# DeepFM kernel: part of the embedding lookups fetched row by row from the sync queue, with the code and table loads moved to the scalar queue

A Trainium2 kernel in raw Bass, reviewed for correctness before it was run.

## The reference

~~~python
import numpy as np
import jax
import jax.numpy as jnp
def _softmax(x, axis=-1):
    return jax.nn.softmax(x, axis=axis)
def _gelu(x):
    return jax.nn.gelu(x, approximate=True)
def _silu(x):
    return jax.nn.silu(x)
def _sigmoid(x):
    return jax.nn.sigmoid(x)
def _layernorm(x, axis=-1, eps=1e-05):
    m = jnp.mean(x, axis=axis, keepdims=True)
    v = jnp.var(x, axis=axis, keepdims=True)
    return (x - m) / jnp.sqrt(v + eps)
def _scatter_add(tgt, idx, src, axis=0):
    return tgt.at[idx].add(src)
def _segment_sum(src, seg, n):
    return jax.ops.segment_sum(src, seg, n)
kernel_name = 'mk_rec_standalone_d1_rec_r8_114307'
def setup_inputs(seed: int=0):
    np.random.seed(seed)
    _w = jnp.asarray
    def _rec_inputs():
        import jax
        import jax.numpy as jnp
        _rk = jax.random.key(seed)
        r_ds_input = -0.00338568 + 1.0005 * jax.random.normal(jax.random.fold_in(_rk, 1), (2048, 13), jnp.float32)
        r_sp_input = jnp.stack([jax.random.randint(jax.random.fold_in(jax.random.fold_in(_rk, 2), 0), (2048,), 2, 12500, jnp.int32), jax.random.randint(jax.random.fold_in(jax.random.fold_in(_rk, 2), 1), (2048,), 1, 99999, jnp.int32), jax.random.randint(jax.random.fold_in(jax.random.fold_in(_rk, 2), 2), (2048,), 0, 12500, jnp.int32), jax.random.randint(jax.random.fold_in(jax.random.fold_in(_rk, 2), 3), (2048,), 5, 12500, jnp.int32), jax.random.randint(jax.random.fold_in(jax.random.fold_in(_rk, 2), 4), (2048,), 20, 99993, jnp.int32), jax.random.randint(jax.random.fold_in(jax.random.fold_in(_rk, 2), 5), (2048,), 0, 99993, jnp.int32), jax.random.randint(jax.random.fold_in(jax.random.fold_in(_rk, 2), 6), (2048,), 2, 99999, jnp.int32), jax.random.randint(jax.random.fold_in(jax.random.fold_in(_rk, 2), 7), (2048,), 2, 99995, jnp.int32), jax.random.randint(jax.random.fold_in(jax.random.fold_in(_rk, 2), 8), (2048,), 0, 99999, jnp.int32), jax.random.randint(jax.random.fold_in(jax.random.fold_in(_rk, 2), 9), (2048,), 2, 99986, jnp.int32), jax.random.randint(jax.random.fold_in(jax.random.fold_in(_rk, 2), 10), (2048,), 4, 99999, jnp.int32), jax.random.randint(jax.random.fold_in(jax.random.fold_in(_rk, 2), 11), (2048,), 15, 99999, jnp.int32), jax.random.randint(jax.random.fold_in(jax.random.fold_in(_rk, 2), 12), (2048,), 0, 99989, jnp.int32), jax.random.randint(jax.random.fold_in(jax.random.fold_in(_rk, 2), 13), (2048,), 5, 99990, jnp.int32), jax.random.randint(jax.random.fold_in(jax.random.fold_in(_rk, 2), 14), (2048,), 2, 99996, jnp.int32), jax.random.randint(jax.random.fold_in(jax.random.fold_in(_rk, 2), 15), (2048,), 3, 99994, jnp.int32), jax.random.randint(jax.random.fold_in(jax.random.fold_in(_rk, 2), 16), (2048,), 0, 99998, jnp.int32), jax.random.randint(jax.random.fold_in(jax.random.fold_in(_rk, 2), 17), (2048,), 13, 99998, jnp.int32), jax.random.randint(jax.random.fold_in(jax.random.fold_in(_rk, 2), 18), (2048,), 10, 12498, jnp.int32), jax.random.randint(jax.random.fold_in(jax.random.fold_in(_rk, 2), 19), (2048,), 0, 99999, jnp.int32), jax.random.randint(jax.random.fold_in(jax.random.fold_in(_rk, 2), 20), (2048,), 0, 99995, jnp.int32), jax.random.randint(jax.random.fold_in(jax.random.fold_in(_rk, 2), 21), (2048,), 1, 99998, jnp.int32), jax.random.randint(jax.random.fold_in(jax.random.fold_in(_rk, 2), 22), (2048,), 1, 99997, jnp.int32), jax.random.randint(jax.random.fold_in(jax.random.fold_in(_rk, 2), 23), (2048,), 2, 99989, jnp.int32), jax.random.randint(jax.random.fold_in(jax.random.fold_in(_rk, 2), 24), (2048,), 6, 12500, jnp.int32), jax.random.randint(jax.random.fold_in(jax.random.fold_in(_rk, 2), 25), (2048,), 2, 99995, jnp.int32)], axis=1)
        return (r_ds_input, r_sp_input)
    r_ds_input, r_sp_input = _rec_inputs()
    def _L0_rec_setup():
        import jax, jax.numpy as jnp
        import numpy as np
        B = 2048
        DS_DIM = 13
        SP_DIM = 26
        NUM_CATS = 12500
        EMBED_DIM = 32
        HID = [256, 128]
        key = jax.random.key(seed)
        ks = jax.random.split(key, 12)
        ds_input = jax.random.normal(ks[0], (B, DS_DIM), dtype=jnp.float32)
        sp_input = jax.random.randint(ks[1], (B, SP_DIM), 0, NUM_CATS, dtype=jnp.int64)
        xav = float(np.sqrt(2.0 / (NUM_CATS + EMBED_DIM)))
        emb_tables = jax.random.normal(ks[2], (SP_DIM, NUM_CATS, EMBED_DIM), dtype=jnp.float32) * xav
        lin_tables = jax.random.normal(ks[3], (SP_DIM, NUM_CATS, 1), dtype=jnp.float32) * 0.02
        lin_w = jax.random.normal(ks[4], (1, DS_DIM), dtype=jnp.float32) * 0.1
        lin_b = jnp.zeros((1,), dtype=jnp.float32)
        d0 = EMBED_DIM + DS_DIM
        w1 = jax.random.normal(ks[5], (HID[0], d0), dtype=jnp.float32) * float(np.sqrt(1.0 / d0))
        b1 = jnp.zeros((HID[0],), dtype=jnp.float32)
        w2 = jax.random.normal(ks[6], (HID[1], HID[0]), dtype=jnp.float32) * float(np.sqrt(1.0 / HID[0]))
        b2 = jnp.zeros((HID[1],), dtype=jnp.float32)
        fw = jax.random.normal(ks[7], (1, HID[1]), dtype=jnp.float32) * float(np.sqrt(1.0 / HID[1]))
        fb = jnp.zeros((1,), dtype=jnp.float32)
        return {'ds_input': ds_input, 'sp_input': sp_input, 'emb_tables': emb_tables, 'lin_tables': lin_tables, 'lin_w': lin_w, 'lin_b': lin_b, 'w1': w1, 'b1': b1, 'w2': w2, 'b2': b2, 'fw': fw, 'fb': fb}
    _L0_rec_all = _L0_rec_setup()
    _L0_rec_in = {k: v for k, v in _L0_rec_all.items() if k in ('emb_tables', 'lin_tables', 'lin_w', 'lin_b', 'w1', 'b1', 'w2', 'b2', 'fw', 'fb')}
    del _L0_rec_all
    return {'r_ds_input': r_ds_input, 'r_sp_input': r_sp_input, 'L0_rec_emb_tables': _L0_rec_in['emb_tables'], 'L0_rec_lin_tables': _L0_rec_in['lin_tables'], 'L0_rec_lin_w': _L0_rec_in['lin_w'], 'L0_rec_lin_b': _L0_rec_in['lin_b'], 'L0_rec_w1': _L0_rec_in['w1'], 'L0_rec_b1': _L0_rec_in['b1'], 'L0_rec_w2': _L0_rec_in['w2'], 'L0_rec_b2': _L0_rec_in['b2'], 'L0_rec_fw': _L0_rec_in['fw'], 'L0_rec_fb': _L0_rec_in['fb']}
def reference(r_ds_input, r_sp_input, L0_rec_emb_tables, L0_rec_lin_tables, L0_rec_lin_w, L0_rec_lin_b, L0_rec_w1, L0_rec_b1, L0_rec_w2, L0_rec_b2, L0_rec_fw, L0_rec_fb):
    import jax
    import jax.numpy as jnp
    def _L0_rec_ref(ds_input, sp_input, emb_tables, lin_tables, lin_w, lin_b, w1, b1, w2, b2, fw, fb):
        import jax, jax.numpy as jnp
        import numpy as np
        B = 2048
        DS_DIM = 13
        SP_DIM = 26
        NUM_CATS = 12500
        EMBED_DIM = 32
        HID = [256, 128]
        F = emb_tables.shape[0]
        fidx = jnp.arange(F)[None, :]
        sp_emb = emb_tables[fidx, sp_input]
        lin_vals = lin_tables[fidx, sp_input, 0]
        lin_output = ds_input @ lin_w.T + lin_b + jnp.sum(lin_vals, axis=1, keepdims=True)
        s = jnp.sum(sp_emb, axis=1)
        bi_pooled = 0.5 * (s * s - jnp.sum(sp_emb * sp_emb, axis=1))
        x = jnp.concatenate([bi_pooled, ds_input], axis=1)
        h = jax.nn.relu(x @ w1.T + b1)
        h = jax.nn.relu(h @ w2.T + b2)
        out = jax.nn.sigmoid(h @ fw.T + fb + lin_output)
        return out
    y = _L0_rec_ref(r_ds_input, r_sp_input, L0_rec_emb_tables, L0_rec_lin_tables, L0_rec_lin_w, L0_rec_lin_b, L0_rec_w1, L0_rec_b1, L0_rec_w2, L0_rec_b2, L0_rec_fw, L0_rec_fb)
    return y
_drawn_inputs = setup_inputs
def setup_inputs(seed=0):
    import zlib
    import numpy as np
    out = dict(_drawn_inputs(seed))
    spreads = {'L0_rec_b1': (0.0, 0.356), 'L0_rec_b2': (0.0, 0.1)}
    factors = {'L0_rec_emb_tables': 8.0}
    for name, (base, spread) in spreads.items():
        noise = np.random.default_rng([zlib.crc32(name.encode()), seed]).standard_normal(out[name].shape)
        drawn = base * np.exp(spread * noise) if base else spread * noise
        out[name] = jnp.asarray(drawn.astype(out[name].dtype))
    for name, factor in factors.items():
        out[name] = (out[name] * factor).astype(out[name].dtype)
    return out
~~~

## The kernel before

This version passed the check below.

Parts that the change does not touch are left out, as marked.

~~~python
import itertools
import concourse.bass as bass
from concourse import mybir
from contextlib import ExitStack
def build_deep_fm(nc, cats, dense_rows, dense_cols, first, sparse, cols, table, tabs, w1x, w2t, b2c, fwc, linw, out):
    fp32 = mybir.dt.float32
    bf16 = mybir.dt.bfloat16
    fp16 = mybir.dt.float16
    f32r = mybir.dt.float32r
    i32 = mybir.dt.int32
    ALU = mybir.AluOpType
    ACT = mybir.ActivationFunctionType
    AX = mybir.AxisListType
    P = 128
    X, B = w1x.shape[0], dense_rows.shape[1]
    TILES = B // P
    F = sparse.shape[1] // TILES
    ROWS = table.shape[0] // F
    CATS = cats
    APART_BY = (ROWS - CATS) // 127
    W = table.shape[1]
    E = W - 1
    H1 = w1x.shape[1]
    H2 = w2t.shape[1]
    HC = H1 // P
    MMF = tabs.shape[0]
    J, CHUNKS = 14, 7
    CS = J * W
    TW = CHUNKS * CS
    assert tabs.shape[2] == TW
    TB = 4
    N = TB * P
    BLOCKS = TILES // TB
    SUMMED = MMF - 1
    A0, B0 = 2 * TB, TILES - 2
    PEF = [MMF if A0 <= t < A0 + TB or t >= B0 else SUMMED for t in range(TILES)]
    CUT = [(1, 10), (2, 0), (2, 10), (3, 4), (3, 12), (4, 8), (5, 6), (6, 2)]
    FIELDS = [[f for f, c in CUT if t in (c, c + 1)] + list(range(PEF[t], F)) for t in range(TILES)]
    GF = [len(FIELDS[t]) for t in range(TILES)]
    GMAX = max(GF)
    SQ, SUM, BOTH = slice(0, E), slice(E, 2 * E), slice(E, E + W)
    LIN = slice(2 * E, 2 * E + 1)
    X_PAIRS, X_LIN, X_DENSE = slice(0, E), slice(E, W), slice(W, X)
    X_SQ, X_END, X_LAST_LIN = slice(2 * E, 3 * E), slice(0, 3 * E), slice(3 * E, 3 * E + 1)
    X_GAP = slice(E, 2 * E)
    V = E + W
    D = linw.shape[1]
    RING = 3
    SLOTS = 3 * CHUNKS
    R = MMF * TILES
    FIRST_ACT = 2
    SINGLE = 5
    def casts_until(f, k):
        return CHUNKS * f + (k + 1 if f < MMF - 1 else min(k, SINGLE) + 1)
    MUL, SHIFT = 293, 12
    assert all(h * MUL >> SHIFT == h // J for h in range(J * CHUNKS))
    JOBS = [(f, b * TB + 2 * ((f, b * TB) in CUT)) for f in range(SUMMED) for b in range(BLOCKS)] + [(SUMMED, A0), (SUMMED, B0)]
    NJ = len(JOBS)
    SIZE = [TB - 2 * ((f, t // TB * TB) in CUT or (f, t // TB * TB + 2) in CUT or t == B0) for f, t in JOBS]
    WHOLE = [sum(n == TB for n in SIZE[:j + 1]) for j in range(NJ)]
    PAIR = [sum(SIZE[:j]) // 2 for j in range(NJ)]
    PAIRS = sum(SIZE) // 2
    CANDS = 3
    DVE_GATES = [3, 2, 2, 2, 2] + [3] * (NJ - 9) + [2] * 4
    ACT_GATES = [CHUNKS - n for n in DVE_GATES]
    DVE_UNTIL = [sum(DVE_GATES[:j]) for j in range(NJ + 1)]
    ACT_UNTIL = [sum(ACT_GATES[:j]) for j in range(NJ + 1)]
    FIRST_OF = [min(j for j, (g, t) in enumerate(JOBS) if g == f) for f in range(MMF)]
    SUMMED_OF = [JOBS.index((SUMMED - 1, b * TB)) for b in range(BLOCKS)]
    PICKED_BY = [PAIR[j + 1] for j in SUMMED_OF]
    APART = [t for t in range(TILES) if PEF[t] > SUMMED]
    CHUNK_AT = {(FIRST_OF[f - 1] + c // 2, c % 2): [(f, c)] for f in range(1, MMF - 1) for c in range(CHUNKS)}
    CHUNK_AT[0, 1][:0] = CHUNK_AT.pop((0, 0))
    LAST_AT = {(FIRST_OF[MMF - 2] + c // 4, c % 4): c for c in range(SINGLE)}
    LAST_CAST = FIRST_OF[MMF - 2] + 2
    TILE_AT = {2 * t + 2 + (t + 1) // 4: t for t in range(TILES - 5)}
    TILE_AT[NJ - 7] = TILES - 5
    TILE_IN = {NJ - 4: TILES - 4, NJ - 3: TILES - 3}
    LAST = TILES - 1
    SPLIT = GF[LAST] - 5
    END_PARTS = [range(SPLIT, GF[LAST] - 2), range(GF[LAST] - 2, GF[LAST] - 1), range(GF[LAST] - 1, GF[LAST])]
    def gathered_until(t):
# ... lines 83 to 86 left out
    AT = {(0, 6): TURN, (1, 6): L1A, (2, 2): L1B, (3, 0): L2, (3, 5): L3}
    GROUPS = [range(0, TB), range(TB, 2 * TB), range(B0 - 2, B0), range(A0, A0 + TB), range(B0, B0 + 1), range(B0 + 1, TILES)]
    PAIR_G, A_G, E_G, F_G = range(2, 6)
    HIDDEN = {SUMMED_OF[0] + 2: 0, SUMMED_OF[1] + 2: 1}
    AT_A = {(2, 3): TURN, (2, 6): L1A, (3, 1): L1B, (3, 4): L2}
    HALVES = (0, 4)
    AHEAD = 400
    LET_OF = [[30, 30, 30, 440, 40, 40, 40, 340]] + [[137, 106] * n for n in SIZE[1:NJ - 4]] + [[140] * 8, [140] * 8, [140] * 8, [240] * 4]
    LET = [0] + list(itertools.accumulate(itertools.chain.from_iterable(LET_OF)))
# ... lines 96 to 99 left out
    COLS = [slice(g[0] % TB * P, g[-1] % TB * P + P) for g in GROUPS]
    SAMPLES = [slice(g[0] * P, g[-1] * P + P) for g in GROUPS]
    codes_dram = nc.dram_tensor("codes_dram", (R, P), fp16).ap()
    ctx = ExitStack()
    with ctx:
        def sb(name, shape, dt=fp32):
            return ctx.enter_context(nc.sbuf_tensor(name, shape, dt))
        def pb(name, shape, dt=fp32):
            return ctx.enter_context(nc.psum_tensor(name, shape, dt))
        def sem(name):
            return ctx.enter_context(nc.semaphore(name))
# ... lines 111 to 141 left out
        sub_work = sb("sub_work", [P, TILES * MMF], i32)
        sub_of = sb("sub_of", [P, TILES * MMF])
        sub_i = sb("sub_i", [P, J], i32)
        sub_id = sb("sub_id", [P, J])
        mask = sb("mask", [P, TILES, MMF, J], fp16)
        masked = [sb(f"masked{k}", [P, 2, CS]) for k in range(2)]
        picks = sb("picks", [P, TILES, MMF, W])
        pick_sq = sb("pick_sq", [P, TILES, MMF, E])
        pick_sums = sb("pick_sums", [P, TILES, V])
        last_picks = sb("last_picks", [P, len(APART), V])
        ident = sb("ident", [P, P])
        ident16 = sb("ident16", [P, P], fp16)
        x_and_y = sb("x_and_y", [3 * E + 1, B])
# ... lines 155 to 171 left out
        TOTAL = [bank_b, bank_b, bank_b, bank_a, bank_b, bank_b]
# ... lines 173 to 175 left out
        YP = [bank_b, bank_b, bank_b, end[1][:, 1, :], bank_a, bank_a]
# ... lines 177 to 205 left out
        half_matched = sem("half_matched")
        first_matched = sem("first_matched")
        dense_summed = sem("dense_summed")
        lin_added = sem("lin_added")
        gates_used = sem("gates_used")
        cut_cleared = sem("cut_cleared")
        picked = sem("picked")
        pick_summed = sem("pick_summed")
        picks_squared = sem("picks_squared")
        picks_reduced = sem("picks_reduced")
        last_squared = sem("last_squared")
        gathered = [sem(f"gathered{k}") for k in range(RING)]
        gathered_end = [sem(f"gathered_end{k}") for k in range(3)]
# ... lines 219 to 228 left out
        h2_made = sem("h2_made")
        y_done = sem("y_done")
        y_summed = sem("y_summed")
        y_made = sem("y_made")
        stored = [sem(f"stored{k}") for k in range(2)]
        block = ctx.enter_context(nc.Block(no_gpsimd_drain=True))
        @block.sync
        def _(sp):
            sp.dma_start(first_raw[:, :], first).then_inc(first_idx_in, 16)
            for c in range(CHUNKS):
                sp.dma_start(stage[:, c * CS:(c + 1) * CS], tabs[0, :, c * CS:(c + 1) * CS]).then_inc(first_in[c], 16)
                if c == 1:
                    sp.dma_start(col_raw[:, :], cols).then_inc(cols_in, 16)
            sp.dma_start(idx_raw[:, :], sparse).then_inc(idx_in, 16)
            sp.wait_ge(gaps_cleared, 2)
            sp.dma_start(xT[X_DENSE, :], dense_rows).then_inc(weights_in, 16)
            sp.dma_start(w1_sb[0:X, :], w1x).then_inc(weights_in, 16)
            sp.dma_start(w2_sb[:, :, :], w2t.rearrange("(c p) n -> p c n", p=P)).then_inc(weights_in, 16)
            sp.dma_start(b2_sb[:, :], b2c).then_inc(weights_in, 16)
            sp.dma_start(fw_sb[:, :], fwc).then_inc(weights_in, 16)
            sp.dma_start(linw_sb[:, :], linw).then_inc(weights_in, 16)
            sp.dma_start(dense_sb[:, :, :].rearrange("p t d -> p (t d)"), dense_cols).then_inc(weights_in, 16)
            sp.wait_ge(col_step, 8)
            sp.dma_start(codes_dram.rearrange("(r k) p -> r (k p)", k=2), col_code[:, :]).then_inc(codes_out, 16)
            sp.wait_ge(codes_out, 16)
            def load_codes(j):
                f, t = JOBS[j]
                src = codes_dram[f * TILES + t:f * TILES + t + SIZE[j], :].rearrange("t p -> (t p)")
                sp.dma_start(codes[j % 3][:, 0:SIZE[j] * P],
                             src.unsqueeze(0).broadcast_to([P, SIZE[j] * P])).then_inc(codes_in[j % 3], 16)
            for j in range(2, 4):
                load_codes(j)
            for f in range(1, MMF):
                sp.wait_ge(low_made, casts_until(f - 1, CHUNKS - 1))
                sp.dma_start(stage[:, :], tabs[f, :, :]).then_inc(stage_in, 16)
                for j in range(FIRST_OF[f - 1] + 4, min(FIRST_OF[f] + 4, NJ)):
                    sp.wait_ge(distance_made, ACT_UNTIL[j - 2])
                    if j > 4:
                        sp.wait_ge(key_copied, j - 4)
                    load_codes(j)
            for m in range(len(GROUPS)):
                sp.wait_ge(y_made, m + 1)
                sp.dma_start(out[SAMPLES[m], :].rearrange("n o -> o n"),
                             y_last if m == F_G else y[:, m % 2, COLS[m]]).then_inc(stored[m % 2], 16)
            sp.wait_ge(stored[0], 16 * 3)
            sp.wait_ge(stored[1], 16 * 3)
        @block.gpsimd
        def _(pool):
            pool.iota(field_base[:, :], pattern=[[ROWS, F]], base=0, channel_multiplier=0).then_inc(made_ids, 1)
            pool.iota(last_row_i[:, :], pattern=[[1, 1]], base=CATS - 1, channel_multiplier=APART_BY).then_inc(made_ids, 1)
            pool.iota(key_i[:, 0, :], pattern=[[P, CHUNKS]], base=0, channel_multiplier=1).then_inc(made_ids, 1)
            pool.iota(key_i[:, 1, :], pattern=[[-P, CHUNKS]], base=0, channel_multiplier=-1).then_inc(made_ids, 1)
# ... lines 281 to 305 left out
        def _(dve):
            def first_rows():
                nc.vector.tensor_scalar(first_wrap[:, :], first_raw[:, :], 0, CATS, ALU.is_lt, ALU.mult).then_inc(key_step, 1)
                dve.wait_ge(key_step, 2)
                nc.vector.scalar_tensor_tensor(first_wrap[:, :], first_raw[:, :], last_row[:, 0:1], first_wrap[:, :], ALU.min,
                                               ALU.add).then_inc(key_step, 1)
                dve.wait_ge(key_step, 3)
                nc.vector.scalar_tensor_tensor(row_idx[:, 0:F], first_wrap[:, 0:F], 0, field_base[:, :], ALU.max,
                                               ALU.add).then_inc(idx_set, 1)
                nc.vector.tensor_scalar(key_cat[:, :], first_wrap[:, F:], 0, CATS - 1, ALU.max, ALU.min).then_inc(key_step, 1)
                dve.wait_ge(key_step, 4)
                nc.vector.tensor_scalar(key_hi[:, :], key_cat[:, :], 7, None, ALU.arith_shift_right).then_inc(key_step, 1)
                nc.vector.tensor_scalar(key_lo[:, :], key_cat[:, :], P - 1, None, ALU.bitwise_and).then_inc(key_step, 1)
                dve.wait_ge(key_step, 6)
                nc.vector.tensor_scalar(key_hi[:, :], key_hi[:, :], MUL, None, ALU.mult).then_inc(key_step, 1)
                dve.wait_ge(key_step, 7)
                nc.vector.tensor_scalar(key_cat[:, :], key_hi[:, :], SHIFT, None, ALU.arith_shift_right).then_inc(key_step, 1)
                dve.wait_ge(key_step, 8)
                nc.vector.scalar_tensor_tensor(key_code[:, :], key_cat[:, :], P, key_lo[:, :], ALU.mult,
                                               ALU.add).then_inc(key_step, 1)
            def other_rows():
                wrap = masked[1][:, :, :].rearrange("p t m -> p (t m)")[:, 0:TILES * F]
                nc.vector.tensor_scalar(wrap, idx_raw[:, :], 0, CATS, ALU.is_lt, ALU.mult).then_inc(idx_step, 1)
                dve.wait_ge(idx_step, 1)
                nc.vector.scalar_tensor_tensor(idx_raw[:, :], idx_raw[:, :], last_row[:, 0:1], wrap, ALU.min,
                                               ALU.add).then_inc(idx_step, 1)
                dve.wait_ge(idx_step, 2)
                nc.vector.scalar_tensor_tensor(
                    row_idx[:, F:].rearrange("p (t f) -> p t f", f=F), idx_raw[:, F:].rearrange("p (t f) -> p t f", f=F),
                    0, field_base[:, :].unsqueeze(1).broadcast_to([P, TILES - 1, F]), ALU.max, ALU.add).then_inc(idx_set, 1)
            def find_codes(part):
                if part == 0:
                    dve.wait_ge(cols_in, 16)
                    nc.vector.tensor_scalar(col_wrap[:, :], col_raw[:, :], 0, CATS, ALU.is_lt, ALU.mult).then_inc(col_step, 1)
                    dve.wait_ge(col_step, 1)
                    nc.vector.scalar_tensor_tensor(col_wrap[:, :], col_raw[:, :], CATS - 1, col_wrap[:, :], ALU.min,
                                                   ALU.add).then_inc(col_step, 1)
                    dve.wait_ge(col_step, 2)
                    nc.vector.tensor_scalar(col_raw[:, :], col_wrap[:, :], 0, None, ALU.max).then_inc(col_step, 1)
                    dve.wait_ge(col_step, 3)
                    nc.vector.tensor_scalar(col_hi[:, :], col_raw[:, :], 7, None, ALU.arith_shift_right).then_inc(col_step, 1)
                else:
                    nc.vector.tensor_scalar(col_wrap[:, :], col_raw[:, :], P - 1, None, ALU.bitwise_and).then_inc(col_step, 1)
                    dve.wait_ge(col_step, 5)
                    nc.vector.tensor_scalar(col_hi[:, :], col_hi[:, :], MUL, None, ALU.mult).then_inc(col_step, 1)
                    dve.wait_ge(col_step, 6)
                    nc.vector.tensor_scalar(col_raw[:, :], col_hi[:, :], SHIFT, None, ALU.arith_shift_right).then_inc(col_step, 1)
                    dve.wait_ge(col_step, 7)
                    nc.vector.scalar_tensor_tensor(col_code[:, :], col_raw[:, :], P, col_wrap[:, :], ALU.mult,
                                                   ALU.add).then_inc(col_step, 1)
            def find_subs():
                nc.vector.tensor_scalar(sub_hi[:, :].rearrange("p (t f) -> p t f", f=MMF),
                                        idx_raw[:, :].rearrange("p (t f) -> p t f", f=F)[:, :, 0:MMF], 0, CATS - 1,
                                        ALU.max, ALU.min).then_inc(sub_step, 1)
                dve.wait_ge(sub_step, 1)
                nc.vector.tensor_scalar(sub_hi[:, :], sub_hi[:, :], 7, None, ALU.arith_shift_right).then_inc(sub_step, 1)
                dve.wait_ge(sub_step, 2)
                nc.vector.tensor_scalar(sub_work[:, :], sub_hi[:, :], MUL, None, ALU.mult).then_inc(sub_step, 1)
                dve.wait_ge(sub_step, 3)
                nc.vector.tensor_scalar(sub_work[:, :], sub_work[:, :], SHIFT, None,
                                        ALU.arith_shift_right).then_inc(sub_step, 1)
                dve.wait_ge(sub_step, 4)
                nc.vector.scalar_tensor_tensor(sub_of[:, :], sub_work[:, :], -J, sub_hi[:, :], ALU.mult,
# ... lines 369 to 376 left out
            def make_gates(j, k0, k1):
                if j < 2:
                    dve.wait_ge(key_spread, 2 * j + 1)
                else:
                    dve.wait_ge(key_copied, j - 1)
                for k in range(k0, k1):
                    g = j * CHUNKS + k
# ... lines 384 to 387 left out
            def low_piece(f, c0, c1):
                dve.wait_ge(high_made, casts_until(f, c1 - 1))
                nc.vector.tensor_tensor(low[f % 2][:, c0:c1, :].rearrange("p c m -> p (c m)"),
                                        stage[:, c0 * CS:c1 * CS],
                                        high[f % 2][:, c0:c1, :].rearrange("p c m -> p (c m)"),
                                        ALU.subtract).then_inc(low_made, 1)
            def low_chunk(f, c):
                dve.wait_ge(high_shown, (f - 1) * CHUNKS + c + 1)
                nc.vector.tensor_tensor(low[f % 2][:, c, :], stage[:, c * CS:(c + 1) * CS], bank_b[:, 0:CS],
                                        ALU.subtract).then_inc(low_made, 1)
            def pick(j, h):
                f, t = JOBS[j][0], JOBS[j][1] + 2 * h
# ... lines 400 to 406 left out
                dve.wait_ge(mask_made, t // TB + 1)
                nc.vector.tensor_tensor(masked[p % 2][:, :, :].rearrange("p t (s w) -> p t s w", w=W),
                                        cand[p % CANDS][:, :, 0:CS].rearrange("p t (s w) -> p t s w", w=W),
                                        mask[:, t:t + 2, f, :].unsqueeze(3).broadcast_to([P, 2, J, W]),
                                        ALU.mult).then_inc(picked, 1)
                dve.wait_ge(picked, p + 1)
                to = picks[:, t:t + 2, f, :]
                if f == SUMMED:
                    to = last_picks[:, APART.index(t):APART.index(t) + 2, BOTH]
                nc.vector.tensor_reduce(to, masked[p % 2][:, :, :].rearrange("p t (s w) -> p t w s", w=W),
                                        AX.X, ALU.add).then_inc(pick_summed, 1)
            def pick_last(i):
                p, t = PAIRS - 1, B0 + i
                if i == 0:
                    dve.wait_ge(first_matched, 1)
                else:
                    dve.wait_ge(gates_used, NJ * CHUNKS)
                dve.wait_ge(pick_summed, p - 1)
                nc.vector.tensor_tensor(masked[p % 2][:, i, :].rearrange("p (s w) -> p s w", w=W),
                                        cand[p % CANDS][:, i, 0:CS].rearrange("p (s w) -> p s w", w=W),
                                        mask[:, t, SUMMED, :].unsqueeze(2).broadcast_to([P, J, W]),
                                        ALU.mult).then_inc(picked, 1)
                dve.wait_ge(picked, p + 1 + i)
                nc.vector.tensor_reduce(last_picks[:, TB + i, BOTH], masked[p % 2][:, i, :].rearrange("p (s w) -> p w s", w=W),
                                        AX.X, ALU.add).then_inc(pick_summed, 1)
            def sum_dense():
                dve.wait_ge(weights_in, 16 * 7)
                nc.vector.tensor_tensor(dense_sb[:, :, :], dense_sb[:, :, :],
                                        linw_sb[:, :].unsqueeze(1).broadcast_to([P, TILES, D]),
                                        ALU.mult).then_inc(dense_summed, 1)
                dve.wait_ge(dense_summed, 1)
                nc.vector.tensor_reduce(dense_lin[:, :], dense_sb[:, :, :], AX.X, ALU.add).then_inc(dense_summed, 1)
            def sum_picks(b, i0, i1, parts):
                c = slice(b * TB + i0, b * TB + i1)
                dve.wait_ge(pick_summed, PICKED_BY[b])
                dve.wait_ge(reduced, 2 * min(b * TB + TB, B0))
                dve.wait_ge(cut_cleared, len(CUT))
                nc.vector.tensor_reduce(pick_sums[:, c, BOTH], picks[:, c, 0:parts, :].rearrange("p t f w -> p t w f"),
                                        AX.X, ALU.add).then_inc(picks_reduced, 1)
            def add_dense(b, n):
                c = slice(b * TB, (b + 1) * TB)
                dve.wait_ge(dense_summed, 2)
                dve.wait_ge(picks_reduced, n)
                nc.vector.tensor_tensor(pick_sums[:, c, V - 1], pick_sums[:, c, V - 1], dense_lin[:, c],
                                        ALU.add).then_inc(lin_added, 1)
            def sum_pick_squares(b, i0, i1, parts, n):
                c = slice(b * TB + i0, b * TB + i1)
                dve.wait_ge(picks_squared, n)
                nc.vector.tensor_reduce(pick_sums[:, c, SQ], pick_sq[:, c, 0:parts, :].rearrange("p t f e -> p t e f"),
                                        AX.X, ALU.add).then_inc(picks_reduced, 1)
            def sum_rows(t, n, f0, f1, to, to_sq):
                nc.vector.tensor_reduce(to, rows[t % RING][:, f0 * W:f1 * W]
                                        .rearrange("p (f w) -> p w f", w=W), AX.X, ALU.add).then_inc(reduced, 1)
                dve.wait_ge(squared, n + 1)
                nc.vector.tensor_reduce(to_sq, squares[:, f0 * E:f1 * E]
                                        .rearrange("p (f e) -> p e f", e=E), AX.X, ALU.add).then_inc(reduced, 1)
            def sum_tile(t):
                dve.wait_ge(gathered[t % RING], gathered_until(t))
                sum_rows(t, t, 0, GF[t], picks[:, t, SUMMED, :], pick_sq[:, t, SUMMED, :])
            def make_x(m):
                w = COLS[m]
                dve.wait_ge(sums_squared, m + 1)
                nc.vector.tensor_tensor(xT[X_PAIRS, SAMPLES[m]], sum_sq[SUM, w], TOTAL[m][SQ, w], ALU.subtract).then_inc(x_made, 1)
            def copy_sums(m):
                dve.wait_ge(folded, m + 1)
                nc.vector.tensor_copy(x_and_y[X_SQ, SAMPLES[m]], TOTAL[m][SQ, COLS[m]]).then_inc(x_made, 1)
                nc.vector.tensor_copy(x_and_y[X_LAST_LIN, SAMPLES[m]], TOTAL[m][LIN, COLS[m]]).then_inc(lin_copied, 1)
            def relu1(m, c):
                w = COLS[m]
                dve.wait_ge(h1_done, m * HC + c + 1)
                nc.vector.tensor_scalar(h1[:, c, w], (H1A, H1B)[c][m][:, w], 0.0, None, ALU.max).then_inc(h1_made[c], 1)
            def add_lin(m):
                w = COLS[m]
# ... lines 480 to 505 left out
            find_codes(1)
            for k in range(4, CHUNKS):
                low_piece(0, k, k + 1)
            make_gates(1, 0, DVE_GATES[1])
            dve.wait_ge(idx_in, 16)
            other_rows()
            for f, t in CUT:
                nc.vector.memset(picks[:, t:t + 2, f, :], 0.0).then_inc(cut_cleared, 1)
            nc.vector.tensor_copy(sub_id[:, :], sub_i[:, :]).then_inc(consts_made, 1)
            find_subs()
            dve.wait_ge(consts_made, 5)
            dve.wait_ge(sub_step, 5)
            make_mask(0)
            for j in range(NJ - 2):
# ... lines 520 to 560 left out
                if j == 5:
                    dve.wait_ge(weights_in, 16 * 7)
                    nc.vector.tensor_scalar(w1_sb[X_SQ, :], w1_sb[X_PAIRS, :], -0.5, None, ALU.mult).then_inc(w1_scaled, 1)
                    nc.vector.tensor_scalar(w1_sb[X_PAIRS, :], w1_sb[X_PAIRS, :], 0.5, None, ALU.mult).then_inc(w1_scaled, 1)
                    sum_dense()
            sum_picks(BLOCKS - 1, 0, 2, MMF)
# ... lines 567 to 571 left out
            pick(NJ - 2, 0)
            dve.wait_ge(gathered[B0 % RING], gathered_until(B0))
            sum_rows(B0, B0, 0, GF[B0], sums[:, 0, BOTH], sums[:, 0, SQ])
            pick(NJ - 2, 1)
# ... lines 576 to 578 left out
            make_x(E_G)
            dve.wait_ge(gathered[LAST % RING], gathered_until(LAST) - 16 * (GF[LAST] - SPLIT))
            sum_rows(LAST, LAST, 0, SPLIT, sums[:, 1, BOTH], sums[:, 1, SQ])
            pick_last(1)
# ... lines 583 to 587 left out
        def _(act):
            def high_piece(f, c0, c1):
                nc.scalar.copy(high[f % 2][:, c0:c1, :].rearrange("p c m -> p (c m)"),
                               stage[:, c0 * CS:c1 * CS]).then_inc(high_made, 1)
            def high_chunk(f, c):
                if c == 0:
                    act.wait_ge(stage_in, 16 * f)
                    if f >= 2:
                        act.wait_ge(gates_used, FIRST_OF[f - 1] * CHUNKS)
                high_piece(f, c, c + 1)
                act.wait_ge(high_made, casts_until(f, c))
                act.wait_ge(low_made, casts_until(f, c) - 1)
                nc.scalar.copy(bank_b[:, 0:CS], high[f % 2][:, c, :]).then_inc(high_shown, 1)
            def copy_keys(j):
                act.wait_ge(codes_in[j % 3], codes_until(j))
                act.wait_ge(dve_gates, DVE_UNTIL[j])
                nc.scalar.copy(bank_a[:, 0:SIZE[j] * P], codes[j % 3][:, 0:SIZE[j] * P]).then_inc(key_copied, 1)
            def measure(j, k):
                c = DVE_GATES[j] + k
                keys = bank_b if j < 2 else codes[j % 3]
                nc.scalar.activation(distance[:, k, 0:SIZE[j] * P], keys[:, 0:SIZE[j] * P], ACT.Square,
                                     bias=minus_key[:, c:c + 1]).then_inc(distance_made, 1)
            def clip(j, k):
                g = j * CHUNKS + DVE_GATES[j] + k
                act.wait_ge(distance_made, ACT_UNTIL[j] + k + 1)
                if g >= SLOTS:
                    act.wait_ge(gates_used, g - SLOTS + 1)
                nc.scalar.activation(gates[:, g % SLOTS, 0:SIZE[j] * P], distance[:, k, 0:SIZE[j] * P], ACT.Relu, bias=one[:, 0:1],
                                     scale=-1.0).then_inc(act_gates, 1)
            def make_gates(j, k0, k1):
                act.wait_ge(act_gates, ACT_UNTIL[j - 1] + min(k1, ACT_GATES[j - 1]))
                for k in range(k0, k1):
                    measure(j, k)
                for k in range(k0, k1):
                    clip(j, k)
            def square_picks(b, i0, i1):
                c = slice(b * TB + i0, b * TB + i1)
                act.wait_ge(pick_summed, PICKED_BY[b])
                act.wait_ge(cut_cleared, len(CUT))
                nc.scalar.activation(pick_sq[:, c, 0:SUMMED, :], picks[:, c, 0:SUMMED, 0:E],
                                     ACT.Square).then_inc(picks_squared, 1)
            def square_last(i0, i1):
                act.wait_ge(pick_summed, PAIRS - 3 + i1 // 2 if i1 <= TB else PAIRS - 1 + i1 - TB)
                nc.scalar.activation(last_picks[:, i0:i1, SQ], last_picks[:, i0:i1, SUM],
                                     ACT.Square).then_inc(last_squared, 1)
            def square_rows(t, at, f0, f1):
                if at >= 1:
                    act.wait_ge(reduced, 2 * at)
                nc.scalar.activation(
                    squares[:, f0 * E:f1 * E].rearrange("p (f e) -> p f e", e=E),
                    rows[t % RING][:, f0 * W:f1 * W].rearrange("p (f w) -> p f w", w=W)[:, :, 0:E],
                    ACT.Square).then_inc(squared, 1)
            def square_tile(t):
                act.wait_ge(gathered[t % RING], gathered_until(t))
                square_rows(t, t, 0, GF[t])
            def square_sums(m):
                w = COLS[m]
                act.wait_ge(folded, m + 1)
                if m >= 1:
                    act.wait_ge(x_made, m)
                nc.scalar.activation(sum_sq[SUM, w], TOTAL[m][SUM, w], ACT.Square).then_inc(sums_squared, 1)
                if m < F_G:
                    nc.scalar.copy(xT[X_LIN, SAMPLES[m]], TOTAL[m][LIN, w]).then_inc(lin_copied, 1)
            def relu1(m, c):
                w = COLS[m]
                act.wait_ge(h1_done, m * HC + c + 1)
                nc.scalar.activation(h1[:, c, w], (H1A, H1B)[c][m][:, w], ACT.Relu).then_inc(h1_made[c], 1)
            def relu2(m):
                w = COLS[m]
                act.wait_ge(h2_done, m + 1)
                nc.scalar.activation(h2[:, w], H2P[m][:, w], ACT.Relu, bias=b2_sb[:, 0:1]).then_inc(h2_made, 1)
            def sigmoid(m):
                w = COLS[m]
                act.wait_ge(y_summed, m + 1)
                nc.scalar.activation(y[:, m % 2, w], y[:, m % 2, w], ACT.Sigmoid).then_inc(y_made, 1)
            def square_end(part):
                f = slice(END_PARTS[part][0] - SPLIT, END_PARTS[part][-1] + 1 - SPLIT)
                act.wait_ge(gathered_end[part], 16 * len(END_PARTS[part]))
                nc.scalar.activation(end_rows[:, f, SQ], end_rows[:, f, SUM], ACT.Square).then_inc(end_squared, 1)
            def square_last_sums(m):
                act.wait_ge(folded, m + 1)
                nc.scalar.activation(x_and_y[X_PAIRS, SAMPLES[m]], TOTAL[m][SUM, COLS[m]], ACT.Square).then_inc(sums_squared, 1)
            def last_sigmoid(m):
                w = COLS[m]
                act.wait_ge(y_done, m + 1)
                nc.scalar.activation(y_last, YP[m][0:1, w], ACT.Sigmoid).then_inc(y_made, 1)
            def high_first(c):
                act.wait_ge(first_in[c], 16)
                high_piece(0, c, c + 1)
            high_first(0)
            act.wait_ge(consts_made, 4)
            act.wait_ge(key_spread, 2)
            measure(0, 0)
            high_first(1)
            high_first(2)
            for k in range(ACT_GATES[0]):
# ... lines 684 to 686 left out
                clip(0, k)
            act.wait_ge(key_spread, 4)
            make_gates(1, 0, ACT_GATES[1])
            act.wait_ge(weights_in, 16 * 7)
            for j in range(NJ - 2):
                if j in HIDDEN:
# ... lines 693 to 701 left out
                if j - 1 in SUMMED_OF:
                    square_picks(SUMMED_OF.index(j - 1), 0, TB)
                if j in HIDDEN:
                    relu1(HIDDEN[j], 1)
                else:
                    make_gates(j + 2, FIRST_ACT, ACT_GATES[j + 2])
                for at in range(1, 4):
                    if (j, at) in LAST_AT:
                        high_chunk(MMF - 1, LAST_AT[j, at])
                if j == LAST_CAST:
                    high_piece(MMF - 1, SINGLE, CHUNKS)
                for f, c in CHUNK_AT.get((j, 1), ()):
                    high_chunk(f, c)
                if j in TILE_AT:
                    square_tile(TILE_AT[j])
                if j in TILE_IN:
                    square_tile(TILE_IN[j])
                if j in HIDDEN:
                    make_gates(j + 2, FIRST_ACT, ACT_GATES[j + 2])
                    relu2(HIDDEN[j])
                    sigmoid(HIDDEN[j])
            square_picks(BLOCKS - 1, 0, 2)
            square_picks(BLOCKS - 1, 2, TB)
            square_sums(PAIR_G)
            square_tile(B0)
            relu1(PAIR_G, 0)
            relu1(PAIR_G, 1)
            square_last(0, 2)
# ... lines 730 to 736 left out
            square_sums(E_G)
            act.wait_ge(gathered[LAST % RING], gathered_until(LAST) - 16 * (GF[LAST] - SPLIT))
            square_rows(LAST, LAST, 0, SPLIT)
            relu2(A_G)
# ... lines 741 to 754 left out
        def _(pe):
            def chunk(j, i, k):
                f = JOBS[j][0]
                g = j * CHUNKS + k
                if i == 0:
                    if k < DVE_GATES[j]:
                        pe.wait_ge(dve_gates, DVE_UNTIL[j] + k + 1)
                    else:
                        pe.wait_ge(act_gates, ACT_UNTIL[j] + (k - DVE_GATES[j]) + 1)
                    if j == FIRST_OF[f] and (f < MMF - 1 or k <= SINGLE):
                        pe.wait_ge(low_made, casts_until(f, k))
                to = cand[(PAIR[j] + i // 2) % CANDS][:, i % 2, 0:CS]
                gate = gates[:, g % SLOTS, i * P:(i + 1) * P]
# ... lines 768 to 775 left out
                elif j == NJ - 1 and k == CHUNKS - 1:
                    last.then_inc(first_matched, 1)
            def turn(m, t, parts=()):
                last = turn_picks(m, t, not parts and t not in APART)
                if t in APART:
# ... lines 781 to 783 left out
                return last
            def turn_picks(m, t, end_of=False):
                c = slice(t % TB * P, (t % TB + 1) * P)
                return nc.tensor.matmul(TOTAL[m][0:V, c], pick_sums[:, t, :], ident[:, :], start=True, stop=end_of)
            def turn_last_picks(m, t, end_of):
# ... lines 789 to 791 left out
                return nc.tensor.matmul(TOTAL[m][0:V, c], last_picks[:, i, :], ident[:, :], start=False, stop=end_of)
            def turn_rows(m, t, at, end_of):
                c = slice(t % TB * P, (t % TB + 1) * P)
                pe.wait_ge(reduced, 2 * (B0 + at) + 2)
# ... lines 796 to 904 left out
            pe.wait_ge(y_summed, PAIR_G + 1)
            pe.wait_ge(picks_reduced, 2 * BLOCKS + 2)
            turn(E_G, B0, (0,)).then_inc(folded, 1)
            chunk(j, 1, 2)
            layer2(A_G)
# ... lines 910 to 932 left out
def kernel(r_ds_input, r_sp_input, L0_rec_emb_tables, L0_rec_lin_tables, L0_rec_lin_w, L0_rec_lin_b,
# ... lines 934 to 940 left out
    B = sp.shape[0]
    F, C, E = emb.shape
    H1, H2 = w1.shape[0], w2.shape[0]
    P, M = 128, 9
    J, CHUNKS = 14, 7
# ... lines 946 to 961 left out
        "w2t": np.ascontiguousarray(w2.T),
        "b2c": b2.reshape(H2, 1),
        "fwc": fw.reshape(H2, 1),
        "linw": np.ascontiguousarray(np.broadcast_to(
            np.concatenate([lin_w.reshape(-1), lin_b.reshape(1), fb.reshape(1)]), (P, lin_w.size + 2))),
    }
    nc = bacc.Bacc("TRN2", target_bir_lowering=False, num_devices=1)
    aps = [nc.dram_tensor(n, a.shape, mybir.dt.from_np(a.dtype), kind="ExternalInput").ap()
           for n, a in arrays.items()]
    out = nc.dram_tensor("out", (ds.shape[0], 1), mybir.dt.float32, kind="ExternalOutput").ap()
    build_deep_fm(nc, C, *aps, out)
    return run_bass_kernel_spmd(nc, [arrays], core_ids=[0]).results[0]["out"]
~~~

## The change

Three (field, tile pair) lookups are now on neither the one-hot matmul path nor the Pool gathers. The sync engine loads 16 byte offsets at a time into registers and issues one small DMA per sample, straight from the embedding table into `picks`. To free the sync queue for this, the scalar engine now issues the code loads from job 5 on and the table loads from field 2 on, at points in its own loop where the buffers are already free. `picks` rows are padded to `W + 5` words so that each row can be copied as 149 bytes, and the DMA scratch is reduced to make room.

~~~diff
--- before.py
+++ after.py
@@ -33,9 +33,13 @@
     BLOCKS = TILES // TB
     SUMMED = MMF - 1
     A0, B0 = 2 * TB, TILES - 2
     PEF = [MMF if A0 <= t < A0 + TB or t >= B0 else SUMMED for t in range(TILES)]
-    CUT = [(1, 10), (2, 0), (2, 10), (3, 4), (3, 12), (4, 8), (5, 6), (6, 2)]
+    CUT = [(1, 10), (2, 0), (3, 12), (4, 8), (5, 6), (6, 2)]
+    BY_ROW = [(3, 4), (2, 14), (6, 12)]
+    ROW = W + 5
+    assert all(t % 2 == 0 and f < SUMMED for f, t in BY_ROW)
+    OFF = CUT + BY_ROW
     FIELDS = [[f for f, c in CUT if t in (c, c + 1)] + list(range(PEF[t], F)) for t in range(TILES)]
     GF = [len(FIELDS[t]) for t in range(TILES)]
     GMAX = max(GF)
     SQ, SUM, BOTH = slice(0, E), slice(E, 2 * E), slice(E, E + W)
@@ -53,12 +57,14 @@
     def casts_until(f, k):
         return CHUNKS * f + (k + 1 if f < MMF - 1 else min(k, SINGLE) + 1)
     MUL, SHIFT = 293, 12
     assert all(h * MUL >> SHIFT == h // J for h in range(J * CHUNKS))
-    JOBS = [(f, b * TB + 2 * ((f, b * TB) in CUT)) for f in range(SUMMED) for b in range(BLOCKS)] + [(SUMMED, A0), (SUMMED, B0)]
+    JOBS = [(f, b * TB + 2 * ((f, b * TB) in OFF)) for f in range(SUMMED) for b in range(BLOCKS)] + [(SUMMED, A0), (SUMMED, B0)]
     NJ = len(JOBS)
-    SIZE = [TB - 2 * ((f, t // TB * TB) in CUT or (f, t // TB * TB + 2) in CUT or t == B0) for f, t in JOBS]
+    SIZE = [TB - 2 * ((f, t // TB * TB) in OFF or (f, t // TB * TB + 2) in OFF or t == B0) for f, t in JOBS]
     WHOLE = [sum(n == TB for n in SIZE[:j + 1]) for j in range(NJ)]
+    AT_ONCE = 16
+    BYTES = 4 * W + 17
     PAIR = [sum(SIZE[:j]) // 2 for j in range(NJ)]
     PAIRS = sum(SIZE) // 2
     CANDS = 3
     DVE_GATES = [3, 2, 2, 2, 2] + [3] * (NJ - 9) + [2] * 4
@@ -72,8 +78,9 @@
     CHUNK_AT = {(FIRST_OF[f - 1] + c // 2, c % 2): [(f, c)] for f in range(1, MMF - 1) for c in range(CHUNKS)}
     CHUNK_AT[0, 1][:0] = CHUNK_AT.pop((0, 0))
     LAST_AT = {(FIRST_OF[MMF - 2] + c // 4, c % 4): c for c in range(SINGLE)}
     LAST_CAST = FIRST_OF[MMF - 2] + 2
+    TABLE_AT = {FIRST_OF[f] - 5: f for f in range(2, MMF)}
     TILE_AT = {2 * t + 2 + (t + 1) // 4: t for t in range(TILES - 5)}
     TILE_AT[NJ - 7] = TILES - 5
     TILE_IN = {NJ - 4: TILES - 4, NJ - 3: TILES - 3}
     LAST = TILES - 1
@@ -144,9 +151,9 @@
         sub_i = sb("sub_i", [P, J], i32)
         sub_id = sb("sub_id", [P, J])
         mask = sb("mask", [P, TILES, MMF, J], fp16)
         masked = [sb(f"masked{k}", [P, 2, CS]) for k in range(2)]
-        picks = sb("picks", [P, TILES, MMF, W])
+        picks = sb("picks", [P, TILES, MMF, ROW])
         pick_sq = sb("pick_sq", [P, TILES, MMF, E])
         pick_sums = sb("pick_sums", [P, TILES, V])
         last_picks = sb("last_picks", [P, len(APART), V])
         ident = sb("ident", [P, P])
@@ -208,8 +215,10 @@
         dense_summed = sem("dense_summed")
         lin_added = sem("lin_added")
         gates_used = sem("gates_used")
         cut_cleared = sem("cut_cleared")
+        col_bytes_made = sem("col_bytes_made")
+        by_row_in = [sem(f"by_row_in{k}") for k in range(2 * len(BY_ROW))]
         picked = sem("picked")
         pick_summed = sem("pick_summed")
         picks_squared = sem("picks_squared")
         picks_reduced = sem("picks_reduced")
@@ -231,8 +240,13 @@
         y_summed = sem("y_summed")
         y_made = sem("y_made")
         stored = [sem(f"stored{k}") for k in range(2)]
         block = ctx.enter_context(nc.Block(no_gpsimd_drain=True))
+        def load_codes(eng, j):
+            f, t = JOBS[j]
+            src = codes_dram[f * TILES + t:f * TILES + t + SIZE[j], :].rearrange("t p -> (t p)")
+            eng.dma_start(codes[j % 3][:, 0:SIZE[j] * P],
+                          src.unsqueeze(0).broadcast_to([P, SIZE[j] * P])).then_inc(codes_in[j % 3], 16)
         @block.sync
         def _(sp):
             sp.dma_start(first_raw[:, :], first).then_inc(first_idx_in, 16)
             for c in range(CHUNKS):
@@ -250,23 +264,33 @@
             sp.dma_start(dense_sb[:, :, :].rearrange("p t d -> p (t d)"), dense_cols).then_inc(weights_in, 16)
             sp.wait_ge(col_step, 8)
             sp.dma_start(codes_dram.rearrange("(r k) p -> r (k p)", k=2), col_code[:, :]).then_inc(codes_out, 16)
             sp.wait_ge(codes_out, 16)
-            def load_codes(j):
-                f, t = JOBS[j]
-                src = codes_dram[f * TILES + t:f * TILES + t + SIZE[j], :].rearrange("t p -> (t p)")
-                sp.dma_start(codes[j % 3][:, 0:SIZE[j] * P],
-                             src.unsqueeze(0).broadcast_to([P, SIZE[j] * P])).then_inc(codes_in[j % 3], 16)
-            for j in range(2, 4):
-                load_codes(j)
-            for f in range(1, MMF):
-                sp.wait_ge(low_made, casts_until(f - 1, CHUNKS - 1))
-                sp.dma_start(stage[:, :], tabs[f, :, :]).then_inc(stage_in, 16)
-                for j in range(FIRST_OF[f - 1] + 4, min(FIRST_OF[f] + 4, NJ)):
+            for j in range(2, 5):
+                if j > 3:
                     sp.wait_ge(distance_made, ACT_UNTIL[j - 2])
-                    if j > 4:
-                        sp.wait_ge(key_copied, j - 4)
-                    load_codes(j)
+                load_codes(sp, j)
+                if j == 3:
+                    sp.wait_ge(low_made, casts_until(0, CHUNKS - 1))
+                    sp.dma_start(stage[:, :], tabs[1, :, :]).then_inc(stage_in, 16)
+            table_bytes = table.rearrange("r w -> (r w)").bitcast(mybir.dt.uint8)
+            def load_rows(k, c):
+                f, t = BY_ROW[k]
+                line = (f * TILES + t) // 2
+                regs = [sp.alloc_register(f"row{k}_{c}_{i}") for i in range(AT_ONCE)]
+                sp.load(regs, col_raw[line:line + 1, c:c + AT_ONCE])
+                for i in range(AT_ONCE):
+                    p, u = (c + i) % P, (c + i) // P
+                    at = sp.snap(regs[i], donate=True, min_val=0, max_val=(CATS - 1) * 4 * W)
+                    sp.dma_start(picks[p:p + 1, t + u, f, :].bitcast(mybir.dt.uint8)[:, 0:BYTES],
+                                 table_bytes[f * ROWS * W * 4:(f + 1) * ROWS * W * 4][bass.ds(at, BYTES)].unsqueeze(0),
+                                 ).then_inc(by_row_in[2 * k + u], 16)
+                for r in regs:
+                    sp.free_register(r)
+            sp.wait_ge(col_bytes_made, 1)
+            for k in range(len(BY_ROW)):
+                for c in range(0, 2 * P, AT_ONCE):
+                    load_rows(k, c)
             for m in range(len(GROUPS)):
                 sp.wait_ge(y_made, m + 1)
                 sp.dma_start(out[SAMPLES[m], :].rearrange("n o -> o n"),
                              y_last if m == F_G else y[:, m % 2, COLS[m]]).then_inc(stored[m % 2], 16)
@@ -348,11 +372,11 @@
                     nc.vector.tensor_scalar(col_wrap[:, :], col_raw[:, :], P - 1, None, ALU.bitwise_and).then_inc(col_step, 1)
                     dve.wait_ge(col_step, 5)
                     nc.vector.tensor_scalar(col_hi[:, :], col_hi[:, :], MUL, None, ALU.mult).then_inc(col_step, 1)
                     dve.wait_ge(col_step, 6)
-                    nc.vector.tensor_scalar(col_raw[:, :], col_hi[:, :], SHIFT, None, ALU.arith_shift_right).then_inc(col_step, 1)
+                    nc.vector.tensor_scalar(col_hi[:, :], col_hi[:, :], SHIFT, None, ALU.arith_shift_right).then_inc(col_step, 1)
                     dve.wait_ge(col_step, 7)
-                    nc.vector.scalar_tensor_tensor(col_code[:, :], col_raw[:, :], P, col_wrap[:, :], ALU.mult,
+                    nc.vector.scalar_tensor_tensor(col_code[:, :], col_hi[:, :], P, col_wrap[:, :], ALU.mult,
                                                    ALU.add).then_inc(col_step, 1)
             def find_subs():
                 nc.vector.tensor_scalar(sub_hi[:, :].rearrange("p (t f) -> p t f", f=MMF),
                                         idx_raw[:, :].rearrange("p (t f) -> p t f", f=F)[:, :, 0:MMF], 0, CATS - 1,
@@ -409,9 +433,9 @@
                                         cand[p % CANDS][:, :, 0:CS].rearrange("p t (s w) -> p t s w", w=W),
                                         mask[:, t:t + 2, f, :].unsqueeze(3).broadcast_to([P, 2, J, W]),
                                         ALU.mult).then_inc(picked, 1)
                 dve.wait_ge(picked, p + 1)
-                to = picks[:, t:t + 2, f, :]
+                to = picks[:, t:t + 2, f, 0:W]
                 if f == SUMMED:
                     to = last_picks[:, APART.index(t):APART.index(t) + 2, BOTH]
                 nc.vector.tensor_reduce(to, masked[p % 2][:, :, :].rearrange("p t (s w) -> p t w s", w=W),
                                         AX.X, ALU.add).then_inc(pick_summed, 1)
@@ -440,9 +464,12 @@
                 c = slice(b * TB + i0, b * TB + i1)
                 dve.wait_ge(pick_summed, PICKED_BY[b])
                 dve.wait_ge(reduced, 2 * min(b * TB + TB, B0))
                 dve.wait_ge(cut_cleared, len(CUT))
-                nc.vector.tensor_reduce(pick_sums[:, c, BOTH], picks[:, c, 0:parts, :].rearrange("p t f w -> p t w f"),
+                for k in range(2 * len(BY_ROW)):
+                    if BY_ROW[k // 2][1] // TB == b:
+                        dve.wait_ge(by_row_in[k], 16 * P)
+                nc.vector.tensor_reduce(pick_sums[:, c, BOTH], picks[:, c, 0:parts, 0:W].rearrange("p t f w -> p t w f"),
                                         AX.X, ALU.add).then_inc(picks_reduced, 1)
             def add_dense(b, n):
                 c = slice(b * TB, (b + 1) * TB)
                 dve.wait_ge(dense_summed, 2)
@@ -461,9 +488,9 @@
                 nc.vector.tensor_reduce(to_sq, squares[:, f0 * E:f1 * E]
                                         .rearrange("p (f e) -> p e f", e=E), AX.X, ALU.add).then_inc(reduced, 1)
             def sum_tile(t):
                 dve.wait_ge(gathered[t % RING], gathered_until(t))
-                sum_rows(t, t, 0, GF[t], picks[:, t, SUMMED, :], pick_sq[:, t, SUMMED, :])
+                sum_rows(t, t, 0, GF[t], picks[:, t, SUMMED, 0:W], pick_sq[:, t, SUMMED, :])
             def make_x(m):
                 w = COLS[m]
                 dve.wait_ge(sums_squared, m + 1)
                 nc.vector.tensor_tensor(xT[X_PAIRS, SAMPLES[m]], sum_sq[SUM, w], TOTAL[m][SQ, w], ALU.subtract).then_inc(x_made, 1)
@@ -508,10 +535,11 @@
                 low_piece(0, k, k + 1)
             make_gates(1, 0, DVE_GATES[1])
             dve.wait_ge(idx_in, 16)
             other_rows()
+            nc.vector.tensor_scalar(col_raw[:, :], col_raw[:, :], 4 * W, None, ALU.mult).then_inc(col_bytes_made, 1)
             for f, t in CUT:
-                nc.vector.memset(picks[:, t:t + 2, f, :], 0.0).then_inc(cut_cleared, 1)
+                nc.vector.memset(picks[:, t:t + 2, f, 0:W], 0.0).then_inc(cut_cleared, 1)
             nc.vector.tensor_copy(sub_id[:, :], sub_i[:, :]).then_inc(consts_made, 1)
             find_subs()
             dve.wait_ge(consts_made, 5)
             dve.wait_ge(sub_step, 5)
@@ -601,8 +629,15 @@
             def copy_keys(j):
                 act.wait_ge(codes_in[j % 3], codes_until(j))
                 act.wait_ge(dve_gates, DVE_UNTIL[j])
                 nc.scalar.copy(bank_a[:, 0:SIZE[j] * P], codes[j % 3][:, 0:SIZE[j] * P]).then_inc(key_copied, 1)
+            def next_codes(j):
+                act.wait_ge(distance_made, ACT_UNTIL[j - 2])
+                act.wait_ge(key_copied, j - 4)
+                load_codes(act, j)
+            def next_table(f):
+                act.wait_ge(low_made, casts_until(f - 1, CHUNKS - 1))
+                act.dma_start(stage[:, :], tabs[f, :, :]).then_inc(stage_in, 16)
             def measure(j, k):
                 c = DVE_GATES[j] + k
                 keys = bank_b if j < 2 else codes[j % 3]
                 nc.scalar.activation(distance[:, k, 0:SIZE[j] * P], keys[:, 0:SIZE[j] * P], ACT.Square,
@@ -623,8 +658,11 @@
             def square_picks(b, i0, i1):
                 c = slice(b * TB + i0, b * TB + i1)
                 act.wait_ge(pick_summed, PICKED_BY[b])
                 act.wait_ge(cut_cleared, len(CUT))
+                for k in range(2 * len(BY_ROW)):
+                    if BY_ROW[k // 2][1] // TB == b:
+                        act.wait_ge(by_row_in[k], 16 * P)
                 nc.scalar.activation(pick_sq[:, c, 0:SUMMED, :], picks[:, c, 0:SUMMED, 0:E],
                                      ACT.Square).then_inc(picks_squared, 1)
             def square_last(i0, i1):
                 act.wait_ge(pick_summed, PAIRS - 3 + i1 // 2 if i1 <= TB else PAIRS - 1 + i1 - TB)
@@ -704,8 +742,12 @@
                 if j in HIDDEN:
                     relu1(HIDDEN[j], 1)
                 else:
                     make_gates(j + 2, FIRST_ACT, ACT_GATES[j + 2])
+                    if j + 5 < NJ:
+                        next_codes(j + 5)
+                    if j in TABLE_AT:
+                        next_table(TABLE_AT[j])
                 for at in range(1, 4):
                     if (j, at) in LAST_AT:
                         high_chunk(MMF - 1, LAST_AT[j, at])
                 if j == LAST_CAST:
@@ -719,8 +761,10 @@
                 if j in HIDDEN:
                     make_gates(j + 2, FIRST_ACT, ACT_GATES[j + 2])
                     relu2(HIDDEN[j])
                     sigmoid(HIDDEN[j])
+                if j + 5 < NJ and j in HIDDEN:
+                    next_codes(j + 5)
             square_picks(BLOCKS - 1, 0, 2)
             square_picks(BLOCKS - 1, 2, TB)
             square_sums(PAIR_G)
             square_tile(B0)
@@ -964,9 +1008,9 @@
         "fwc": fw.reshape(H2, 1),
         "linw": np.ascontiguousarray(np.broadcast_to(
             np.concatenate([lin_w.reshape(-1), lin_b.reshape(1), fb.reshape(1)]), (P, lin_w.size + 2))),
     }
-    nc = bacc.Bacc("TRN2", target_bir_lowering=False, num_devices=1)
+    nc = bacc.Bacc("TRN2", target_bir_lowering=False, num_devices=1, dynamic_dma_scratch_size=4096)
     aps = [nc.dram_tensor(n, a.shape, mybir.dt.from_np(a.dtype), kind="ExternalInput").ap()
            for n, a in arrays.items()]
     out = nc.dram_tensor("out", (ds.shape[0], 1), mybir.dt.float32, kind="ExternalOutput").ap()
     build_deep_fm(nc, C, *aps, out)
~~~

## The check

The check is the build for the chip, then a run in the instruction-level simulator with its race detector on. The run must end, and the outputs must be finite and agree with the reference within bounds. The ways it can end:

A. it passes
B. a data race: two accesses to the same memory (SBUF, PSUM or DRAM) that nothing orders, a PSUM bank conflict among them
C. a semaphore race: a wait that different increments can meet, or an increment or clear that is not ordered with a wait and can change what the wait sees
D. deadlock or hang: instructions wait on each other for ever, whether the build finds the cycle, the simulator stops, or the run times out
E. NaN or inf turns up in an output or on the way
F. wrong values: finite, but they differ from the reference by more than the check allows
G. a read of memory that was never written or still holds another tile's data, or an access out of bounds
H. the build refuses the kernel: no space, an operand or instruction that the hardware rules do not allow, or a check of the builder such as low-precision accumulation
I. the chip stops the program with an error

## The review, before the run

The sizes, inferred from `P, M = 128, 9`, are MMF 9, SUMMED 8, TILES 16 and NJ 34.

**Offsets.** `find_codes(1)` now keeps its shifted value in `col_hi`, so `col_raw` still holds the clamped index.
- Both readers of `col_raw` finish before `wait_ge(col_step, 5)`, so the in-place multiply by `4 * W` is ordered after them.
- The largest product is 12499·132 = 1,649,868. That is below 2^24, so it is exact in VectorE's fp32 arithmetic.
- SP waits for `col_bytes_made` before its first load.
- `line = (f * TILES + t) // 2` gives 26, 23 and 54, matching the `(r k) p -> r (k p)` layout of `codes_dram`.

**Row DMAs.** 149 bytes fit the 152-byte pitch of a `picks` row, and the 17 extra bytes land in padding.
- Every other visible reader or writer now slices `0:W` or `0:E`.
- The largest read end is 1,650,017 bytes. It stays inside a field's slice once `ROWS` exceeds `CATS`, as the spare last rows provide.
- Nothing else writes these cells: jobs 13, 11 and 27 shrink to one pair through `OFF`, and the memsets follow `CUT` only.

**`by_row_in`.** Each of the six semaphores receives 128 × 16 = 2048, and both `sum_picks` and `square_picks` wait for `16 * P`. Block 1 waits on indices 0 and 1, and block 3 on 2 to 5. Only the full total is awaited, so several DMAs in flight on one semaphore are harmless.

**`codes`.** SP loads jobs 2 to 4, and ACT loads `j + 5` for j = 0 to 28, which is jobs 5 to 33.
- `next_codes(j)` waits for `ACT_UNTIL[j - 2]` measures and `j - 4` key copies. That covers every reader of job j−3 in the same slot.
- In loop iteration j those are the measures and key copy of job j+2. They must already stand earlier in the stream, because `measure` relies on the `codes_in` wait in `copy_keys`.
- Job 5 follows ACT's wait on job 2's `codes_in`. That orders the SP and ACT increments of the semaphore, and also orders ACT's read of `codes_dram` after `codes_out`.

**`stage`.** `TABLE_AT` is {3:2, 7:3, 11:4, 15:5, 19:6, 23:7, 27:8}.
- Chunk 6 of field f−1 falls at `(4f - 5, 0)`. `next_table(f)` waits for 7f low chunks, and each low chunk follows its high cast.
- The risk is a cycle: ACT blocked here while DVE needs a later `square_tile` (iterations 11, 15 and 27).
- Elsewhere, ACT's `(j, 1)` `high_chunk` already waits for DVE's `(j, 0)` low chunk before `square_tile`. If DVE's loop order is uniform, there is no cycle.
- `stage_in` mixes an SP and an ACT issuer, but ACT waits for 16 before it issues field 2.

**Derived counts.** PAIRS goes from 59 to 58. `PAIR`, `WHOLE`, `PICKED_BY`, `gathered_until` and `cut_cleared` (six memsets, `len(CUT)`) all follow the lists. Total gathers fall from 298 to 294, GMAX stays 19, and `LET_OF` follows `SIZE`. The hidden Pool pacing must still release the last gathers, and nothing visible argues against it.

**Space.** `picks` grows by 2,880 bytes per partition, while the scratch gives back 12,288. One gather is 128 rows over 16 engines, which should fit the smaller rings.

**Numerics.** The new rows are exact fp32 copies, at least as accurate as the high/low split.

**Least trusted.** `load_rows` comes first: a 16-register `sp.load`, then `snap(donate=True)`, then `free_register`, 48 times over. Next is the race detector's view of single-row DMA writes interleaved with strided DVE writes to `picks`; exact byte regions are disjoint. Third is ACT's new wait inside its loop.

A 0.69, B 0.07, C 0.02, D 0.07, E 0.01, F 0.03, G 0.02, H 0.08, I 0.01

Forecast: A

## The result

The version passed the check. It also gave the right result on a Trainium2 chip.

## Why

The version holds because each moved load kept its waits, and each new row copy has a destination cell of its own and a counted completion. The sizes used here (W = 33, TILES = 16, MMF = 9, NJ = 34) are inferred from the reference and from `P, M = 128, 9`.

**Offsets.** The row copies need the clamped index after `find_codes(1)`. Its shift now writes `col_hi`, so `col_raw` survives. The last reader of `col_raw` in `find_codes` completes before `dve.wait_ge(col_step, 5)` passes, and the multiply by `4 * W` comes later on the same engine. The largest product, 12499 · 132 = 1,649,868, is below 2^24, the limit up to which VectorE's fp32 arithmetic is exact on integers. Had the old destination `col_raw` been kept, the offsets would have been small chunk numbers times 132: legal addresses, wrong rows. SP waits for `col_bytes_made` before its first `sp.load`.

**Which cell is written by whom.** `JOBS` and `SIZE` use `OFF`, while `FIELDS` and the memsets use `CUT`. The pairs (3, 4), (2, 14) and (6, 12) are therefore neither picked, gathered nor cleared. With `CUT` left in `JOBS` and `SIZE`, `pick` would have written the same cells with nothing ordering it against the DMA. With `OFF` in `FIELDS`, those fields would have been counted twice. The assertion on even `t` keeps `line = (f * TILES + t) // 2` on the right row: 26, 23 and 54.

**Padding.** A copy of 149 bytes fits the 152-byte row of `picks`. No printed line writes the padding of other rows, and apart from the row copies the printed reads and writes take `0:W` or `0:E`. A sum that ran over that padding would have read memory that was never written.

**Completion of the rows.** Each of the six semaphores gets 128 · 16 = 2048, and both consumers wait for `16 * P`. Only the full total is awaited, so it does not matter that 128 copies share one semaphore. The Trainium skill's "DMA: Bandwidth & Descriptors" says an HWDGE copy on k engines raises its semaphore by 16 − k at once. A smaller target could then have been met before the data landed.

**Code loads on ACT.** `next_codes(j)` waits for `ACT_UNTIL[j - 2]` measures and `j - 4` key copies. These are all the printed readers of job j − 3, which used the same slot. A wait that covers ACT's own measures, here on `distance_made`, or an explicit drain must stand before the load, because a DMA does not wait for activations still in flight. The last `clip` of the same trip already waits for this count, so the wait in `next_codes` repeats it. For job 5, one key copy must be complete, and that copy waited for job 2's `codes_in`. SP's increment is therefore in before ACT adds its own, and `codes_dram` is already written.

**Table loads on ACT.** `next_table(f)` waits until all 7f low chunks are made, and each low chunk followed its high cast, so `stage` is free. The danger that the review named was a cycle in trips 11, 15 and 27, where `square_tile` follows this wait. There ACT, standing at `next_table`, waits for DVE's low chunk. DVE would close that cycle if it stood earlier, in a `sum_tile` that needs that later `square_tile`. The earlier version already made ACT wait for a low chunk before `square_tile` in other trips, such as 4. The run ended, so no cycle exists.

**Not settled.** The DVE loop, the Pool pacing and `codes_until` lie partly in lines left out. No run shows whether a smaller scratch would also serve, or what happens with any of these waits removed.

## On a chip

A simulator pass leaves open the real landing order of 768 small copies from SP beside loads from ACT, and the real behaviour of the smaller DMA scratch. The run on a Trainium2 chip gave the right result. The landing-order point rests on the skill's DMA page, which says copies on one queue are not ordered in completion; for the scratch, nothing shown goes beyond that run.

## The review in hindsight

The forecast was right. The deciding step was to check every moved load against the readers of its old buffer contents: "That covers every reader of job j−3 in the same slot", and the matching count of 7f low chunks for `stage`. The `by_row_in` totals and the split between `OFF` and `CUT` closed the new data path.

The cycle around `next_table` was handled by a good comparison: ACT already waited for a low chunk before `square_tile` in the version that passed. The condition "If DVE's loop order is uniform" was stated openly, since those lines are left out.

One point was stopped short. `load_rows` was named as least trusted, yet the review gave only the sequence of register calls. It did not say what would have to go wrong, such as a later `sp.load` changing registers that an earlier copy still needed.

## What to carry to other kernels

When DMA issue moves from one engine to another, list the readers of the buffer's old contents and check that the new issuer waits for all of them to complete, its own instructions included. Check also that no consumer placed ahead of the wait's producer needs something the new issuer does only later. When many copies in flight together share one semaphore, a wait on it shows that the data has landed only at their full total. When work is taken out of one path, check every list that counts it: jobs, gathers, clears and waits.
